# A change to a kernel

A Trainium2 kernel in raw Bass. Each change is traced through the code before it is run; then its result is given, and at the end why.

## The inputs

From the reference program:

~~~python
kernel_name = 'mk_gnn_preln_d2_gnn_r32_f0a046'
~~~

The reference program's inputs, by name, type and shape:

~~~text
x: float32 [3125, 128]
src: int32 [53125]
dst: int32 [53125]
L0_gnn_enc_w1: float32 [128, 128]
L0_gnn_enc_b1: float32 [128]
L0_gnn_enc_w2: float32 [128, 128]
L0_gnn_enc_b2: float32 [128]
L0_gnn_conv_w: float32 [5, 128, 128]
L0_gnn_gru_wih: float32 [384, 128]
L0_gnn_gru_whh: float32 [384, 128]
L0_gnn_gru_bih: float32 [384]
L0_gnn_gru_bhh: float32 [384]
L0_gnn_dec_w1: float32 [128, 128]
L0_gnn_dec_b1: float32 [128]
L0_gnn_dec_w2: float32 [128, 128]
L0_gnn_dec_b2: float32 [128]
L1_gnn_W1: float32 [256, 128]
L1_gnn_b1: float32 [256]
L1_gnn_W2: float32 [128, 256]
L1_gnn_b2: float32 [128]
~~~

## The kernel

This version passes the check below. Parts that the changes do not touch are left out, as marked.

~~~python
import concourse.bass as bass
from concourse import mybir
from contextlib import ExitStack
def gnn_kernel(nc, x, src, dst, enc_w1T, enc_b1, enc_w2T, enc_b2, conv_wT, gru_wihT, gru_whhT,
               gru_bih, gru_bhh, dec_w1T, dec_b1, dec_w2T, dec_b2, l1_w1T, l1_b1, l1_w2T, l1_b2, out):
    F32, F16, BF16, I32 = mybir.dt.float32, mybir.dt.float16, mybir.dt.bfloat16, mybir.dt.int32
    FP8 = mybir.dt.float8e3
    ALU, ACT, AX = mybir.AluOpType, mybir.ActivationFunctionType, mybir.AxisListType
    N, F = x.shape
    E = src.shape[0]
    L = conv_wT.shape[0]
    G = 3 * F
    HID = l1_w1T.shape[1]
    P = 125
    T = N // P
    assert T * P == N
    W = 9
    KW = 3
    PW = 116
    assert KW * PW * W >= N
    DP = KW * PW * W
    RL = 25
    NR = E // RL
    assert NR * RL == E
    SL = 2 * P
    TR = NR - SL // RL + 1
    NS = NR // P
    assert NS * P == NR
    LIMIT = 1000.0
    MAGIC = 12582912.0
    TC = 4
    CH = [(t, min(TC, T - t)) for t in range(0, T, TC)]
    NC = len(CH)
    S0 = 64.0
    S1 = 1024.0
    src_t, dst_t = src.tensor, dst.tensor
    table = nc.dram_tensor("edge_table", (TR, 2 * SL), I32, kind="Internal").ap()
    comb_dram = nc.dram_tensor("comb_scratch", (L, F, G), F32, kind="Internal").ap()
    ctx = ExitStack()
    with ctx:
        def sb(name, shape, dt):
            return ctx.enter_context(nc.sbuf_tensor(name, shape, dt))
        def sem(name):
            return ctx.enter_context(nc.semaphore(name))
        def carve(region, at, shape, dt):
            size = {F32: 4, I32: 4, F16: 2, BF16: 2}[dt]
            n = size
            for s in shape[1:]:
                n *= s
            v = region[0:shape[0], at:at + n].bitcast(dt)
            if len(shape) == 3:
                v = v.rearrange("p (a b) -> p a b", a=shape[1])
            if len(shape) == 4:
                v = v.rearrange("p (a b c) -> p a b c", a=shape[1], b=shape[2])
            return v
        AT = sb("AT", [128, T * DP], FP8)
        CT = sb("CT", [128, T * N + 3], FP8)
        HT = sb("HT", [128, N], F32)
        H16 = sb("H16", [128, 2, T, 2, F], F16)
        AT3 = AT[:, :].rearrange("p (t d) -> p t d", t=T)
        CT3 = CT[:, 0:T * N].rearrange("p (t s) -> p t s", t=T)
# ... lines 62 to 65 left out
        aggS = sb("aggS", [128, TC * P], F32)
        rS = sb("rS", [128, TC * P], F32)
        zS = sb("zS", [128, TC * P], F32)
        nS = sb("nS", [128, TC * P], F32)
        bias = sb("bias", [128, 16], F32)
# ... lines 71 to 74 left out
        deg = sb("deg", [128, T], F32)
        dinv = sb("dinv", [128, T], F32)
        dinvs = sb("dinvs", [128, T], F32)
        stat = sb("stat", [128, TC, 6], F32)
        mv = sb("mv", [128, T, 2], F32)
        lnsc = sb("lnsc", [128, T], F32)
# ... lines 81 to 83 left out
        mhalf = sb("mhalf", [128, T], F32)
        lnb = sb("lnb", [128, T], F32)
        X32 = H16[:, 1, :, :, :].rearrange("p t h f -> p (t h f)").bitcast(F32).rearrange("p (t f) -> p t f", t=T)
        (B_R, B_Z, B_HN, B_IN, B_E1, B_E2, B_D1, B_L1) = range(8)
        PS = [ctx.enter_context(nc.psum_tensor(f"PS{i}", [128, 512], F32)) for i in range(8)]
        o = [0]
        def early(shape, dt):
            size = {F32: 4, I32: 4, F16: 2, BF16: 2}[dt]
            n = size
            for s in shape[1:]:
                n *= s
            v = carve(CT, o[0], shape, dt)
            o[0] += (n + 31) // 32 * 32
            return v
# ... lines 98 to 112 left out
        WB = 4
        J = 2 * WB
# ... lines 115 to 117 left out
        NG = KW * WB // 2
# ... lines 119 to 127 left out
        def late(shape, dt):
            size = {F32: 4, I32: 4, F16: 2, BF16: 2}[dt]
            n = size
            for d in shape[1:]:
                n *= d
            v = carve(AT, p2[0], shape, dt)
            p2[0] += (n + 31) // 32 * 32
            return v
        w1 = late([128, HID], F32)
        w2 = late([128, HID // F, F], F32)
        l1b2 = late([128, F], F32)
        onesL = late([128, 128], F32)
        dinvB = late([128, N], F32)
        diagD = late([P, T, P], F32)
        U32 = late([P, T, F], F32)
        OUT = late([P, T, F], F32)
        V16 = H16[:, 0, :, :, :]
# ... lines 145 to 147 left out
        def spare(r, shape, dt):
            n = 2 if dt == F16 else 4
            for d in shape[1:]:
                n *= d
            v = carve((AT, CT)[r], gp[r], shape, dt)
            gp[r] += (n + 31) // 32 * 32
            return v
        gH, gA, gB, gD, gH1, gH2 = [spare(0, [128, N], F32) for _ in range(6)]
        gX, gU = [spare(1, [P, T, F], F32) for _ in range(2)]
        EC = E // T
# ... lines 158 to 164 left out
        AGG, RB, ZB, NB, IB, TB, CB = (0, 1), 2, 3, 4, 5, 6, 7
        NBLK = T * T
        NCG = (NBLK + 3) // 4
        CPS = 6
        SPOT = [12, 14, 16, 18, 20, 23]
        CHOST = [q for q in range(L * NC) if q < NC or q % NC]
        cgroups = lambda q: ([m for m in range(CPS * CHOST.index(q), CPS * CHOST.index(q) + CPS) if m < NCG]
                             if q in CHOST else [])
        s_tab = sem("s_tab"); s_samp = sem("s_samp"); s_idxl = sem("s_idxl")
# ... lines 174 to 184 left out
        s_S = sem("s_S"); s_agg = sem("s_agg"); s_gN = sem("s_gN"); s_gR = sem("s_gR"); s_gZ = sem("s_gZ")
# ... lines 186 to 189 left out
        s_x1 = sem("s_x1"); s_lsc = sem("s_lsc"); s_diagD = sem("s_diagD"); s_dB = sem("s_dB"); s_dBs = sem("s_dBs")
        s_u = sem("s_u"); s_uhl = sem("s_uhl"); s_1S = sem("s_1S"); s_1a = sem("s_1a"); s_1g = sem("s_1g")
        s_1h = sem("s_1h"); s_1p = sem("s_1p"); s_1hi = sem("s_1hi"); s_1lo = sem("s_1lo")
        s_2S = sem("s_2S"); s_2a = sem("s_2a"); s_2t = sem("s_2t"); s_2o = sem("s_2o"); s_onesL = sem("s_onesL")
        s_chk = sem("s_chk"); s_chksum = sem("s_chksum"); s_flag = sem("s_flag")
        g_x = sem("g_x"); g_w = sem("g_w"); g_mv = sem("g_mv"); g_rs = sem("g_rs"); g_ln = sem("g_ln")
        g_un = sem("g_un"); g_ut = sem("g_ut"); g_utc = sem("g_utc"); g_e1 = sem("g_e1"); g_e1s = sem("g_e1s")
# ... lines 197 to 205 left out
        def evac_block_group(eng, m):
            b0, nb = 4 * m, min(4, NBLK - 4 * m)
            eng.wait_ge(s_cfull, m + 1)
            if 4 * m + nb > T * (T - 1):
                eng.wait_ge(s_deg, T)
            if m < 2:
                eng.wait_ge(s_combst, 16)
            o_, i_ = CT[0:P, b0 * P:(b0 + nb) * P], PS[CB][0:P, 0:nb * P]
            if m % 2 == 0:
                nc.vector.tensor_copy(o_, i_, saturate=False).then_inc(s_cev[0], 1)
            else:
                nc.scalar.activation(o_, i_, ACT.Copy, saturate=False).then_inc(s_cev[1], 1)
        def general_vector(dve):
            n = [0]
            def link(ins):
                n[0] += 1
                ins.then_inc(g_chain, 1)
                dve.wait_ge(g_chain, n[0])
            def norm(k):
                for t in range(T):
                    link(nc.vector.bn_stats(stat[0:P, 0, :], gX[:, t, :]))
                    link(nc.vector.bn_aggr(mv[0:P, t, :], stat[0:P, 0, :]))
                nc.vector.tensor_scalar(mv[0:P, :, 1], mv[0:P, :, 1], 1e-5, None, ALU.add).then_inc(g_mv, 1)
                dve.wait_ge(g_rs, k + 1)
                nc.vector.scalar_tensor_tensor(lnb[0:P, :], mv[0:P, :, 0], -1.0, lnsc[0:P, :], ALU.mult, ALU.mult
                                               ).then_inc(g_ln, 1)
# ... lines 232 to 251 left out
            with dve.Fori(0, L) as l:
# ... lines 253 to 257 left out
                for c, (t0, nt) in enumerate(CH):
                    w = nt * P
                    H = gH[:, t0 * P:t0 * P + w]
# ... lines 261 to 306 left out
        def general_tensor(pe):
            def to_features(k):
                for c, (t0, nt) in enumerate(CH):
                    pe.wait_ge(g_un, k * T + t0 + nt)
                    if k * NC + c >= 1:
                        pe.wait_ge(g_utc, k * NC + c)
                    for j in range(nt):
                        last = nc.tensor.transpose(PS[TB][:, j * P:(j + 1) * P], gU[:, t0 + j, :], ident[0:P, 0:P])
                    last.then_inc(g_ut, 1)
# ... lines 316 to 324 left out
            with pe.Fori(0, L) as l:
                pe.wait_ge(g_cw, l * 16 + 16)
                pe.wait_ge(g_agg, l * 2 + 2)
                for c, (t0, nt) in enumerate(CH):
                    w = nt * P
                    H, A = gH[:, t0 * P:t0 * P + w], gA[:, t0 * P:t0 * P + w]
# ... lines 331 to 372 left out
            def normalized(k):
                act.wait_ge(g_ln, k + 1)
                if k:
                    act.wait_ge(g_ut, NC)
                for t in range(T):
                    nc.scalar.activation(gU[:, t, :], gX[:, t, :], ACT.Relu, bias=lnb[0:P, t:t + 1],
                                         scale=lnsc[0:P, t:t + 1]).then_inc(g_un, 1)
                for c, (t0, nt) in enumerate(CH):
                    act.wait_ge(g_ut, k * NC + c + 1)
                    nc.scalar.activation(gB[:, t0 * P:(t0 + nt) * P], PS[TB][:, 0:nt * P], ACT.Copy).then_inc(g_utc, 1)
# ... lines 383 to 450 left out
                def edge_loads(first):
                    with sp.Fori(0, T) as k:
                        sp.wait_ge(g_ebfree, first + k + 1)
                        sp.dma_start(ebuf[:, 0, :], src.rearrange("(k e) -> k e", e=EC)[bass.ds(k, 1), :]
                                     ).then_inc(g_eb, 16)
                        sp.dma_start(ebuf[:, 1, :], dst.rearrange("(k e) -> k e", e=EC)[bass.ds(k, 1), :]
                                     ).then_inc(g_eb, 16)
# ... lines 458 to 471 left out
        def _(pool):
            pool.memset(mhalf[:, :], -0.5).then_inc(s_mhalf, 1)
            pool.memset(ones, 1.0).then_inc(s_ones, 1)
            pool.memset(ident[:, :], 0.0).then_inc(s_id, 1)
            pool.wait_ge(s_id, 1)
            pool.affine_select(out=ident[:, :], in_=ident[:, :], compare_op=ALU.not_equal, fill=1.0,
                               base=0, pattern=[[-1, 128]], channel_multiplier=1).then_inc(s_id, 1)
# ... lines 479 to 484 left out
            pool.iota(iotaK, [[1, W * T], [0, J]], base=1, channel_multiplier=0,
                      allow_small_or_imprecise_dtypes=True).then_inc(s_iota, 1)
            pool.wait_ge(s_mhalf, 1)
            pool.wait_ge(s_mv, 1)
            pool.tensor_tensor(lnsc[0:P, :], mv[0:P, :, 1], mhalf[0:P, :], ALU.pow).then_inc(s_rs, 1)
            pool.wait_ge(s_idx, 1)
            pool.wait_ge(s_tab, 32)
            for k in range(KW):
                pool.indirect_dma_start(out=Gt[:, k, :], out_offset=None, in_=table[:, :],
                                        in_offset=bass.IndirectOffsetOnAxis(ap=idx[:, k:k + 1], axis=0)
                                        ).then_inc(s_gath[k], 16)
            for c, (t0, nt) in enumerate(CH):
                pool.wait_ge(s_ehi, c + 1)
                pool.tensor_tensor(H16[0:P, 0, t0:t0 + nt, 1, :],
                                   yS[0:P, 0:nt * F].rearrange("p (t f) -> p t f", t=nt),
                                   H16[0:P, 0, t0:t0 + nt, 0, :], ALU.subtract).then_inc(s_elo, 1)
            pool.wait_ge(s_mv, 2)
            pool.tensor_tensor(dinv[0:P, :], deg[0:P, :], mhalf[0:P, :], ALU.pow).then_inc(s_rs, 1)
            pool.tensor_tensor(lnsc[0:P, :], mv[0:P, :, 1], mhalf[0:P, :], ALU.pow).then_inc(s_rs, 1)
            pool.wait_ge(s_S, L * NC)
            pool.memset(onesL, 1.0).then_inc(s_onesL, 1)
            pool.wait_ge(s_flag, 1)
            with pool.If(pool.value_load(flag[0:1, 0:1], min_val=0, max_val=1000) > 0):
                for k in range(2):
                    pool.wait_ge(g_mv, k + 1)
                    pool.tensor_tensor(lnsc[0:P, :], mv[0:P, :, 1], mhalf[0:P, :], ALU.pow).then_inc(g_rs, 1)
                pool.wait_ge(g_deg, 1)
                pool.tensor_tensor(gD, gD, mhalf[:, 0:1].to_broadcast([128, N]), ALU.pow).then_inc(g_dinv, 1)
        @block.vector
        def _(dve):
            n = [0]
            def link(ins):
                n[0] += 1
                ins.then_inc(s_chain, 1)
                dve.wait_ge(s_chain, n[0])
            dve.wait_ge(s_x, 16)
            def norm_stats(t0, t1):
                for t in range(t0, t1):
                    last = nc.vector.bn_stats(stat[0:P, t - t0, :], X32[0:P, t, :])
                link(last)
                for t in range(t0, t1):
                    last = nc.vector.bn_aggr(mv[0:P, t, :], stat[0:P, t - t0, :])
                link(last)
            for t0, nt in CH:
                norm_stats(t0, t0 + nt)
            nc.vector.tensor_scalar(mv[0:P, :, 1], mv[0:P, :, 1], 1e-5, None, ALU.add).then_inc(s_mv, 1)
            dve.wait_ge(s_rs, 1)
            nc.vector.scalar_tensor_tensor(lnb[0:P, :], mv[0:P, :, 0], -1.0, lnsc[0:P, :], ALU.mult, ALU.mult
                                           ).then_inc(s_ln, 1)
# ... lines 534 to 569 left out
            link(nc.vector.scalar_tensor_tensor(tf, kf, 1.0, tf, ALU.is_ge, ALU.mult))
            nc.vector.scalar_tensor_tensor(kf, kf, float(W), tf, ALU.is_le, ALU.mult).then_inc(s_keys, 1)
            dve.wait_ge(s_ktr, 1)
            for c in range(2):
# ... lines 574 to 588 left out
            def decoded(c):
                t0, nt = CH[c]
                if c == 0:
                    dve.wait_ge(s_x2, 16)
                dve.wait_ge(s_d2, c + 1)
                y = yS[0:P, 0:nt * F].rearrange("p (t f) -> p t f", t=nt)
                nc.vector.tensor_tensor(y, PS[CB][0:P, 0:nt * F].rearrange("p (t f) -> p t f", t=nt),
                                        dec2b[0:P, :].unsqueeze(1).to_broadcast([P, nt, F]),
                                        ALU.add).then_inc(s_d2b, 1)
                dve.wait_ge(s_sg, c + 1)
                link(nc.vector.tensor_tensor(X32[0:P, t0:t0 + nt, :], X32[0:P, t0:t0 + nt, :], y, ALU.add))
                dve.sem_inc(s_x1, 1)
                norm_stats(t0, t0 + nt)
            def decoded_tail():
                decoded(NC - 1)
                dve.wait_ge(s_deg, T)
                link(nc.vector.tensor_reduce(chk[0:P, 0:1], deg[0:P, :], AX.X, ALU.add))
                nc.vector.tensor_scalar(deg[0:P, :], deg[0:P, :], 1.0, 1.0, ALU.add, ALU.max)
                nc.vector.tensor_scalar(mv[0:P, :, 1], mv[0:P, :, 1], 1e-5, None, ALU.add).then_inc(s_mv, 1)
                dve.wait_ge(s_rs, 3)
                nc.vector.tensor_scalar(dinvs[0:P, :], dinv[0:P, :], S0, None, ALU.mult)
                link(nc.vector.scalar_tensor_tensor(lnsc[0:P, :], dinv[0:P, :], S1, lnsc[0:P, :], ALU.mult, ALU.mult))
                nc.vector.scalar_tensor_tensor(lnb[0:P, :], mv[0:P, :, 0], -1.0, lnsc[0:P, :], ALU.mult, ALU.mult
                                               ).then_inc(s_lsc, 1)
                dve.wait_ge(s_S, L * NC)
                nc.vector.tensor_tensor(diagD, ident[0:P, 0:P].unsqueeze(1).to_broadcast([P, T, P]),
                                        dinv[0:P, :].unsqueeze(2).to_broadcast([P, T, P]),
                                        ALU.mult).then_inc(s_diagD, 1)
                for c, (t0, nt) in enumerate(CH):
                    dve.wait_ge(s_u, t0 + nt)
                    hi, lo = V16[0:P, t0:t0 + nt, 0, :], V16[0:P, t0:t0 + nt, 1, :]
                    link(nc.vector.tensor_copy(hi, U32[:, t0:t0 + nt, :]))
                    nc.vector.tensor_tensor(lo, U32[:, t0:t0 + nt, :], hi, ALU.subtract).then_inc(s_uhl, 1)
                dve.wait_ge(s_wts1, 48)
                dve.wait_ge(s_u, T)
                link(nc.vector.tensor_tensor(X32[0:P], X32[0:P], l1b2[0:P, :].unsqueeze(1).to_broadcast([P, T, F]),
                                             ALU.add))
                dve.wait_ge(s_dBs, NC)
                for c in range(NC + 2):
                    if c < NC:
                        n0, w = CH[c][0] * P, CH[c][1] * P
                        dve.wait_ge(s_1S, c + 1)
                        if c >= 1:
                            dve.wait_ge(s_1g, 2 * c)
                        nc.vector.scalar_tensor_tensor(aggS[:, 0:w], PS[AGG[c % 2]][:, 0:w], 1.0 / S1,
                                                       dinvB[:, n0:n0 + w], ALU.mult, ALU.mult).then_inc(s_1a, 1)
                    if c >= 2:
                        t0, nt = CH[c - 2]
                        dve.wait_ge(s_1hi, c - 1)
                        for j in range(nt):
                            last = nc.vector.scalar_tensor_tensor(
                                Z16[:, t0 + j, 1, :], PS[IB][0:P, j * F:j * F + F], dinvs[0:P, t0 + j:t0 + j + 1],
                                Z16[:, t0 + j, 0, :], ALU.mult, ALU.subtract)
                        last.then_inc(s_1lo, 1)
                link(nc.vector.tensor_reduce(chk[0:P, 2:3], Z16[:, :, 0, :], AX.XY, ALU.max, apply_absolute_value=True))
                nc.vector.tensor_scalar(chk[0:P, 2:3], chk[0:P, 2:3], LIMIT * S0, None, ALU.is_gt).then_inc(s_chk, 1)
                dve.wait_ge(s_chksum, 1)
                nc.vector.tensor_scalar(flag_f[:, 0:1], PS[RB][0:1, 0:1], float(E), None, ALU.not_equal)
                nc.vector.tensor_copy(flag_f[:, 1:2], PS[RB][0:1, 1:2])
                link(nc.vector.tensor_copy(flag_f[:, 2:3], PS[RB][0:1, 2:3]))
                link(nc.vector.tensor_reduce(flag_f[:, 3:4], flag_f[:, 0:3], AX.X, ALU.add))
                nc.vector.tensor_copy(flag[:, :], flag_f[:, 3:4]).then_inc(s_flag, 1)
                for c, (t0, nt) in enumerate(CH):
                    dve.wait_ge(s_2t, c + 1)
                    for j in range(nt):
                        last = nc.vector.scalar_tensor_tensor(
                            OUT[:, t0 + j, :], PS[TB][0:P, j * F:j * F + F], dinv[0:P, t0 + j:t0 + j + 1],
                            X32[0:P, t0 + j, :], ALU.mult, ALU.add)
                    last.then_inc(s_2o, 1)
            link(nc.vector.memset(chk[:, :], 0.0))
            dve.wait_ge(s_elo, NC)
            link(nc.vector.tensor_reduce(chk[:, 1:2], HT[:, :], AX.X, ALU.max, apply_absolute_value=True))
            link(nc.vector.tensor_scalar(chk[:, 1:2], chk[:, 1:2], LIMIT, None, ALU.is_gt))
            for l in range(L):
                for c in range(NC + 2):
# ... lines 664 to 668 left out
                    if 1 <= c <= NC:
                        n0, w = CH[c - 1][0] * P, CH[c - 1][1] * P
                        H = HT[:, n0:n0 + w]
                        dve.wait_ge(s_gN, q)
                        dve.wait_ge(s_r, q)
                        nc.vector.scalar_tensor_tensor(rS[:, 0:w], PS[NB][:, 0:w], bias[:, B_HN:B_HN + 1],
                                                       rS[:, 0:w], ALU.add, ALU.mult).then_inc(s_t1, 1)
                        dve.wait_ge(s_t1, q)
                        dve.wait_ge(s_gI, q)
                        nc.vector.tensor_tensor(rS[:, 0:w], PS[IB][:, 0:w], rS[:, 0:w], ALU.add).then_inc(s_t2, 1)
                    if c >= 2 and l < L - 1:
                        t0, nt = CH[c - 2]
                        dve.wait_ge(s_hi, q - 1)
                        nc.vector.scalar_tensor_tensor(
                            H16[0:P, (l + 1) % 2, t0:t0 + nt, 1, :],
                            PS[TB][0:P, 0:nt * F].rearrange("p (t f) -> p t f", t=nt), S0,
                            H16[0:P, (l + 1) % 2, t0:t0 + nt, 0, :], ALU.mult, ALU.subtract).then_inc(s_lo, 1)
                    if 1 <= c <= NC:
                        dve.wait_ge(s_n, q)
# ... lines 688 to 691 left out
                            link(last)
                            last = nc.vector.tensor_scalar(H, H, 0.0, None, ALU.max)
                        last.then_inc(s_h, 1)
                    if l == L - 1 and c >= 3:
                        decoded(c - 3)
            decoded_tail()
            dve.wait_ge(s_flag, 1)
            with dve.If(dve.value_load(flag[0:1, 0:1], min_val=0, max_val=1000) > 0):
                general_vector(dve)
        @block.tensor
        def _(pe):
# ... lines 703 to 766 left out
            def aggregate(bank, w, n0, adj, halves, c, groups=(), loops=False, ready=None, between=None):
                m = list(groups)
                for t in range(T):
                    if between is not None and t % TC == 0:
                        between(t // TC)
                    if ready is not None and t % TC == 0:
                        pe.wait_ge(*ready(t // TC))
                    for h in range(2):
                        last = nc.tensor.matmul(PS[bank][:, 0:w], halves[0:P, t, h, :], adj[0:P, t, n0:n0 + w],
                                                start=(t == 0 and h == 0), stop=(t == T - 1 and h == 1 and not loops))
                    if m and t in SPOT:
                        block_group(m.pop(0))
                if loops:
                    t0, nt = CH[c]
                    for j in range(nt):
                        for h in range(2):
                            last = nc.tensor.matmul(PS[bank][:, j * P:(j + 1) * P], halves[0:P, t0 + j, h, :],
                                                    ident16[0:P, 0:P], start=False, stop=(j == nt - 1 and h == 1))
                return last
            def block_group(m):
                if m >= 1:
                    pe.wait_ge(s_cev[(m - 1) % 2], (m - 1) // 2 + 1)
                b0, nb = 4 * m, min(4, NBLK - 4 * m)
                for j in range(nb):
                    tr, tc = divmod(b0 + j, T)
                    last = nc.tensor.matmul(PS[CB][0:P, j * P:(j + 1) * P], AT3[0:P, tc, tr * P:(tr + 1) * P],
                                            ident16[0:P, 0:P], start=True, stop=True)
                last.then_inc(s_cfull, 1)
            def gates(l, q, c):
                n0, w = CH[c][0] * P, CH[c][1] * P
                H = HT[:, n0:n0 + w]
                cl = comb[:, l % 2, :]
                pe.wait_ge(s_r, q) if q else None
                nc.tensor.matmul(PS[RB][:, 0:w], whh[:, 0:F], H, start=True, stop=False)
                pe.wait_ge(s_z, q) if q else None
                nc.tensor.matmul(PS[ZB][:, 0:w], whh[:, F:2 * F], H, start=True, stop=False)
                pe.wait_ge(s_t1, q) if q else None
                nc.tensor.matmul(PS[NB][:, 0:w], whh[:, 2 * F:G], H, start=True, stop=True).then_inc(s_gN, 1)
                pe.wait_ge(s_agg, q + 1)
                if c == 0:
                    pe.wait_ge(s_comb[l % 2], 16 * (l // 2 + 1))
                nc.tensor.matmul(PS[RB][:, 0:w], cl[:, 0:F], aggS[:, 0:w], start=False, stop=True).then_inc(s_gR, 1)
                nc.tensor.matmul(PS[ZB][:, 0:w], cl[:, F:2 * F], aggS[:, 0:w], start=False, stop=True).then_inc(s_gZ, 1)
                pe.wait_ge(s_t2, q) if q else None
                nc.tensor.matmul(PS[IB][:, 0:w], cl[:, 2 * F:G], aggS[:, 0:w], start=True, stop=True).then_inc(s_gI, 1)
            def decode1(c):
                n0, w = CH[c][0] * P, CH[c][1] * P
                pe.wait_ge(s_h, (L - 1) * NC + c + 1)
                if c == 0:
                    pe.wait_ge(s_lo, (L - 1) * NC)
                else:
                    pe.wait_ge(s_d1s, c)
                nc.tensor.matmul(PS[TB][:, 0:w], dec1[:, :], HT[:, n0:n0 + w], start=True, stop=True).then_inc(s_d1, 1)
            def decode2(c):
                t0, nt = CH[c]
                pe.wait_ge(s_d1s, c + 1)
                if c == 0:
                    pe.wait_ge(s_cev[0], (NCG + 1) // 2)
                    pe.wait_ge(s_cev[1], NCG // 2)
                else:
                    pe.wait_ge(s_d2b, c)
                for j in range(nt):
                    last = nc.tensor.matmul(PS[CB][0:P, j * F:(j + 1) * F], HT[:, (t0 + j) * P:(t0 + j + 1) * P],
                                            dec2[:, :], start=True, stop=True)
                last.then_inc(s_d2, 1)
            pe.wait_ge(s_winfree, NG + PW // WB * NG)
            pe.wait_ge(s_elo, NC)
            pe.wait_ge(s_id16, 1)
            def state_back(l, c):
                t0, nt = CH[c]
                q = l * NC + c
                pe.wait_ge(s_h, q + 1)
                if q >= 1:
                    pe.wait_ge(s_lo, q)
                for j in range(nt):
                    last = nc.tensor.transpose(PS[TB][0:P, j * F:(j + 1) * F],
                                               HT[:, (t0 + j) * P:(t0 + j + 1) * P], ident[:, :])
                last.then_inc(s_tr, 1)
            def last_chunks(l):
                def step(g):
                    if g == 3:
                        gates(l, (l + 1) * NC - 1, NC - 1)
                    if g == NC - 2:
                        state_back(l, NC - 2)
                    if g == NC - 1:
                        state_back(l, NC - 1)
                return step
            for l in range(L):
                for c in range(NC + (2 if l == L - 1 else 0)):
                    q = l * NC + c
                    if c < NC:
                        n0, w = CH[c][0] * P, CH[c][1] * P
                        if q >= 2:
                            pe.wait_ge(s_agg, q - 1)
                        ready = between = None
                        if c == 0 and l >= 1:
                            ready = lambda g: (s_lo, (l - 1) * NC + g + 1)
                            between = last_chunks(l - 1)
                        aggregate(AGG[q % 2], w, n0, AT3, H16[:, l % 2], c, cgroups(q), ready=ready,
                                  between=between).then_inc(s_S, 1)
                    if 1 <= c <= NC:
                        gates(l, q - 1, c - 1)
                    if 2 <= c and l < L - 1:
                        state_back(l, c - 2)
                    if l == L - 1:
                        if c >= 2:
                            decode1(c - 2)
                        if c >= 3:
                            decode2(c - 3)
            decode2(NC - 1)
            pe.wait_ge(s_onesL, 1)
            pe.wait_ge(s_diagD, 1)
            for c, (t0, nt) in enumerate(CH):
                if c >= 2:
                    pe.wait_ge(s_dBs, c - 1)
                nc.tensor.matmul(PS[RB + c % 2][:, 0:nt * P], onesL[0:P, :],
                                 diagD[:, t0:t0 + nt, :].rearrange("p a b -> p (a b)"),
                                 start=True, stop=True).then_inc(s_dB, 1)
            pe.wait_ge(s_wts1, 48)
            pe.wait_ge(s_dBs, NC)
            for c in range(NC + 2):
                if c < NC:
                    n0, w = CH[c][0] * P, CH[c][1] * P
                    if c >= 2:
                        pe.wait_ge(s_1a, c - 1)
                    aggregate(AGG[c % 2], w, n0, CT3, V16, c, loops=True,
                              ready=(lambda g: (s_uhl, g + 1)) if c == 0 else None).then_inc(s_1S, 1)
                if 1 <= c <= NC:
                    w = CH[c - 1][1] * P
                    pe.wait_ge(s_1a, c)
                    if c >= 2:
                        pe.wait_ge(s_1h, 2 * (c - 1))
                    for k in range(HID // F):
                        nc.tensor.matmul(PS[RB + k][:, 0:w], w1[:, k * F:(k + 1) * F], aggS[:, 0:w],
                                         start=True, stop=True).then_inc(s_1g, 1)
                if c >= 2:
                    nt = CH[c - 2][1]
                    pe.wait_ge(s_1h, 2 * (c - 1))
                    if c >= 3:
                        pe.wait_ge(s_1lo, c - 2)
                    for j in range(nt):
                        for k in range(HID // F):
                            last = nc.tensor.matmul(PS[IB][0:P, j * F:(j + 1) * F],
                                                    (rS, zS)[k][:, j * P:(j + 1) * P], w2[:, k, :],
                                                    start=(k == 0), stop=(k == 1))
                    last.then_inc(s_1p, 1)
            for c in range(NC + 1):
                if c == 2:
                    pe.wait_ge(s_chk, 1)
                    nc.tensor.matmul(PS[RB][0:1, 0:3], onesL[:, 0:1], chk[:, 0:3], start=True, stop=True
                                     ).then_inc(s_chksum, 1)
                if c < NC:
                    n0, w = CH[c][0] * P, CH[c][1] * P
                    if c >= 2:
                        pe.wait_ge(s_2a, c - 1)
                    aggregate(AGG[c % 2], w, n0, CT3, Z16, c, loops=True,
                              ready=(lambda g: (s_1lo, g + 1)) if c == 0 else None).then_inc(s_2S, 1)
                if c >= 1:
                    nt = CH[c - 1][1]
                    pe.wait_ge(s_2a, c)
                    if c >= 2:
                        pe.wait_ge(s_2o, c - 1)
                    for j in range(nt):
                        last = nc.tensor.transpose(PS[TB][0:P, j * F:(j + 1) * F], aggS[:, j * P:(j + 1) * P],
                                                   ident[:, :])
                    last.then_inc(s_2t, 1)
            pe.wait_ge(s_flag, 1)
            with pe.If(pe.value_load(flag[0:1, 0:1], min_val=0, max_val=1000) > 0):
                general_tensor(pe)
        @block.scalar
        def _(act):
            def decode_sig(c):
                nt = CH[c][1]
                act.wait_ge(s_d2b, c + 1)
                nc.scalar.activation(yS[0:P, 0:nt * F], yS[0:P, 0:nt * F], ACT.Sigmoid).then_inc(s_sg, 1)
            ndeg = [0]
            def degree(t):
                if ndeg[0] == 0:
                    act.wait_ge(s_combst, 16)
                else:
                    act.wait_ge(s_deg, ndeg[0])
                ndeg[0] += 1
                nc.scalar.activation(CT3[0:P, T - 1, :], AT3[0:P, t, 0:N], ACT.Copy, saturate=False,
                                     accum_out=deg[0:P, t:t + 1]).then_inc(s_deg, 1)
            act.wait_ge(s_ln, 1)
            for t in range(T):
                nc.scalar.activation(X32[0:P, t, :], X32[0:P, t, :], ACT.Relu, bias=lnb[0:P, t:t + 1],
                                     scale=lnsc[0:P, t:t + 1]).then_inc(s_xn, 1)
            act.wait_ge(s_wts, 14 * 16)
            for s in range(NC + 3):
                if s < NC:
                    w = CH[s][1] * P
                    act.wait_ge(s_eX, s + 1)
                    if s >= 1:
                        act.wait_ge(s_e1, s)
                    nc.scalar.activation(aggS[:, 0:w], PS[5][:, 0:w], ACT.Copy).then_inc(s_eXs, 1)
                if 1 <= s <= NC:
                    w = CH[s - 1][1] * P
# ... lines 965 to 997 left out
            for l in range(L):
                for c in range(NC + 2):
# ... lines 1000 to 1025 left out
                    if c >= 2 and l < L - 1:
                        t0, nt = CH[c - 2]
                        act.wait_ge(s_tr, q - 1)
                        nc.scalar.activation(H16[0:P, (l + 1) % 2, t0:t0 + nt, 0, :],
                                             PS[TB][0:P, 0:nt * F].rearrange("p (t f) -> p t f", t=nt),
                                             ACT.Copy, scale=S0).then_inc(s_hi, 1)
                    if 1 <= c <= NC:
                        act.wait_ge(s_t2, q)
# ... lines 1034 to 1039 left out
                                             ).then_inc(s_d1s, 1)
                    if l == L - 1 and c >= 3:
                        decode_sig(c - 3)
            decode_sig(NC - 1)
            act.wait_ge(s_lsc, 1)
            for t in range(T):
                nc.scalar.activation(U32[:, t, :], X32[0:P, t, :], ACT.Relu, bias=lnb[0:P, t:t + 1],
                                     scale=lnsc[0:P, t:t + 1]).then_inc(s_u, 1)
            for c, (t0, nt) in enumerate(CH):
                act.wait_ge(s_dB, c + 1)
                nc.scalar.activation(dinvB[:, t0 * P:(t0 + nt) * P], PS[RB + c % 2][:, 0:nt * P], ACT.Copy
                                     ).then_inc(s_dBs, 1)
            for c in range(1, NC + 2):
                if c <= NC:
                    w = CH[c - 1][1] * P
                    for k in range(HID // F):
                        act.wait_ge(s_1g, 2 * (c - 1) + k + 1)
                        if c >= 2:
                            act.wait_ge(s_1p, c - 1)
                        nc.scalar.activation((rS, zS)[k][:, 0:w], PS[RB + k][:, 0:w], ACT.Relu,
                                             bias=bias[:, B_L1 + k:B_L1 + k + 1]).then_inc(s_1h, 1)
                if c >= 1 and c <= NC:
                    t0, nt = CH[c - 1]
                    act.wait_ge(s_1p, c)
                    for j in range(nt):
                        last = nc.scalar.activation(Z16[:, t0 + j, 0, :], PS[IB][0:P, j * F:j * F + F], ACT.Copy,
                                                    scale=dinvs[0:P, t0 + j:t0 + j + 1])
                    last.then_inc(s_1hi, 1)
            for c in range(NC):
                w = CH[c][1] * P
                act.wait_ge(s_2S, c + 1)
                if c >= 1:
                    act.wait_ge(s_2t, c)
                nc.scalar.activation(aggS[:, 0:w], PS[AGG[c % 2]][:, 0:w], ACT.Copy, scale=1.0 / S0
                                     ).then_inc(s_2a, 1)
            act.wait_ge(s_flag, 1)
            with act.If(act.value_load(flag[0:1, 0:1], min_val=0, max_val=1000) > 0):
                general_scalar(act)
_IN = ['x', 'src', 'dst', 'enc_w1T', 'enc_b1', 'enc_w2T', 'enc_b2', 'conv_wT', 'gru_wihT', 'gru_whhT',
       'gru_bih', 'gru_bhh', 'dec_w1T', 'dec_b1', 'dec_w2T', 'dec_b2', 'l1_w1T', 'l1_b1', 'l1_w2T', 'l1_b2']
def layout(inputs):
# ... lines 1081 to 1085 left out
    H = g('gru_whh').shape[1]
# ... lines 1087 to 1098 left out
def kernel(**inputs):
    import numpy as np
    import concourse.bacc as bacc
    from concourse.bass_utils import run_bass_kernel_spmd
    nc = bacc.Bacc("TRN2", target_bir_lowering=False, num_devices=1)
    arrays = layout(inputs)
    args = [nc.dram_tensor(f"in_{n}", arrays[n].shape, mybir.dt.from_np(arrays[n].dtype),
                           kind="ExternalInput").ap() for n in _IN]
    out = nc.dram_tensor("out", inputs['x'].shape, mybir.dt.float32, kind="ExternalOutput").ap()
    gnn_kernel(nc, *args, out)
    r = run_bass_kernel_spmd(nc, [{f"in_{n}": arrays[n] for n in _IN}], core_ids=[0])
    return np.asarray(r.results[0]["out"])
~~~

## The check

Each version is built for the chip and then run in the instruction-level simulator with its race detector on. The run must end, and the outputs must be finite and agree with the reference within bounds. A version can fail by a data race, a semaphore race, a deadlock, NaN or inf, wrong values, a read of memory that it has not written, or a refusal by the build. The simulator fills memory that was never written with NaN and refuses most reads of bytes that still belong to an earlier tile. The race detector takes semaphore waits and drains, with what follows from them, as order. Queue order serves between TensorE's matmuls and transposes, except in the row-tile case below; on another engine it does not order a compute instruction's write after an earlier compute instruction's read, whatever the distance. It also counts as data races, when nothing orders them, two engines on one PSUM bank and 32-partition quadrant, reads included; two matmuls from different row tiles of one tiling mode into one bank and quadrant; and two Pool instructions in which different Q7 cores both read or both write the same 16 partitions, the cores being counted from each operand's start partition. A wait on an engine's compute instruction covers its earlier compute instructions. Most reads of SBUF or PSUM bytes last written under another tensor's name are refused, padding included.

## Change 1, to the kernel above

~~~diff
--- before.py
+++ after.py
@@ -165,9 +165,9 @@
         AGG, RB, ZB, NB, IB, TB, CB = (0, 1), 2, 3, 4, 5, 6, 7
         NBLK = T * T
         NCG = (NBLK + 3) // 4
-        CPS = 6
-        SPOT = [12, 14, 16, 18, 20, 23]
-        CHOST = [q for q in range(L * NC) if q < NC or q % NC]
+        CPS = 7
+        SPOT = [10, 12, 14, 16, 18, 20, 23]
+        CHOST = [q for q in range(L * NC) if (q == 0 or q % NC) and q % NC < NC - 1]
         cgroups = lambda q: ([m for m in range(CPS * CHOST.index(q), CPS * CHOST.index(q) + CPS) if m < NCG]
                              if q in CHOST else [])
         s_tab = sem("s_tab"); s_samp = sem("s_samp"); s_idxl = sem("s_idxl")
@@ -190,7 +190,7 @@
         s_x1 = sem("s_x1"); s_lsc = sem("s_lsc"); s_diagD = sem("s_diagD"); s_dB = sem("s_dB"); s_dBs = sem("s_dBs")
         s_u = sem("s_u"); s_uhl = sem("s_uhl"); s_1S = sem("s_1S"); s_1a = sem("s_1a"); s_1g = sem("s_1g")
         s_1h = sem("s_1h"); s_1p = sem("s_1p"); s_1hi = sem("s_1hi"); s_1lo = sem("s_1lo")
-        s_2S = sem("s_2S"); s_2a = sem("s_2a"); s_2t = sem("s_2t"); s_2o = sem("s_2o"); s_onesL = sem("s_onesL")
+        s_2S = sem("s_2S"); s_2a = sem("s_2a"); s_2t = sem("s_2t"); s_2o = sem("s_2o"); s_onesL = sem("s_onesL"); s_uh = sem("s_uh")
         s_chk = sem("s_chk"); s_chksum = sem("s_chksum"); s_flag = sem("s_flag")
         g_x = sem("g_x"); g_w = sem("g_w"); g_mv = sem("g_mv"); g_rs = sem("g_rs"); g_ln = sem("g_ln")
         g_un = sem("g_un"); g_ut = sem("g_ut"); g_utc = sem("g_utc"); g_e1 = sem("g_e1"); g_e1s = sem("g_e1s")
@@ -500,9 +500,20 @@
                                    H16[0:P, 0, t0:t0 + nt, 0, :], ALU.subtract).then_inc(s_elo, 1)
             pool.wait_ge(s_mv, 2)
             pool.tensor_tensor(dinv[0:P, :], deg[0:P, :], mhalf[0:P, :], ALU.pow).then_inc(s_rs, 1)
-            pool.tensor_tensor(lnsc[0:P, :], mv[0:P, :, 1], mhalf[0:P, :], ALU.pow).then_inc(s_rs, 1)
-            pool.wait_ge(s_S, L * NC)
-            pool.memset(onesL, 1.0).then_inc(s_onesL, 1)
+            for c in range(NC + 2):
+                if c < NC:
+                    t0, nt = CH[c]
+                    pool.wait_ge(s_mv, 3 + c)
+                    pool.tensor_tensor(lnsc[0:P, t0:t0 + nt], mv[0:P, t0:t0 + nt, 1], mhalf[0:P, 0:nt], ALU.pow
+                                       ).then_inc(s_rs, 1)
+                if c == NC - 3:
+                    pool.wait_ge(s_S, L * NC)
+                    pool.memset(onesL, 1.0).then_inc(s_onesL, 1)
+                for h in [c - (NC - 3)] if NC - 3 <= c < NC else range(3, NC) if c == NC else []:
+                    t0, nt = CH[h]
+                    pool.wait_ge(s_uh, h + 1)
+                    pool.tensor_tensor(V16[0:P, t0:t0 + nt, 1, :], U32[:, t0:t0 + nt, :],
+                                       V16[0:P, t0:t0 + nt, 0, :], ALU.subtract).then_inc(s_uhl, 1)
             pool.wait_ge(s_flag, 1)
             with pool.If(pool.value_load(flag[0:1, 0:1], min_val=0, max_val=1000) > 0):
                 for k in range(2):
@@ -597,40 +608,44 @@
                                         ALU.add).then_inc(s_d2b, 1)
                 dve.wait_ge(s_sg, c + 1)
                 link(nc.vector.tensor_tensor(X32[0:P, t0:t0 + nt, :], X32[0:P, t0:t0 + nt, :], y, ALU.add))
-                dve.sem_inc(s_x1, 1)
                 norm_stats(t0, t0 + nt)
-            def decoded_tail():
-                decoded(NC - 1)
+                nc.vector.tensor_scalar(mv[0:P, t0:t0 + nt, 1], mv[0:P, t0:t0 + nt, 1], 1e-5, None, ALU.add
+                                        ).then_inc(s_mv, 1)
+                dve.wait_ge(s_rs, 2 + c + 1)
+                sc = lnsc[0:P, t0:t0 + nt]
+                link(nc.vector.scalar_tensor_tensor(sc, dinv[0:P, t0:t0 + nt], S1, sc, ALU.mult, ALU.mult))
+                nc.vector.scalar_tensor_tensor(lnb[0:P, t0:t0 + nt], mv[0:P, t0:t0 + nt, 0], -1.0, sc,
+                                               ALU.mult, ALU.mult).then_inc(s_lsc, 1)
+            def degrees():
                 dve.wait_ge(s_deg, T)
                 link(nc.vector.tensor_reduce(chk[0:P, 0:1], deg[0:P, :], AX.X, ALU.add))
-                nc.vector.tensor_scalar(deg[0:P, :], deg[0:P, :], 1.0, 1.0, ALU.add, ALU.max)
-                nc.vector.tensor_scalar(mv[0:P, :, 1], mv[0:P, :, 1], 1e-5, None, ALU.add).then_inc(s_mv, 1)
-                dve.wait_ge(s_rs, 3)
-                nc.vector.tensor_scalar(dinvs[0:P, :], dinv[0:P, :], S0, None, ALU.mult)
-                link(nc.vector.scalar_tensor_tensor(lnsc[0:P, :], dinv[0:P, :], S1, lnsc[0:P, :], ALU.mult, ALU.mult))
-                nc.vector.scalar_tensor_tensor(lnb[0:P, :], mv[0:P, :, 0], -1.0, lnsc[0:P, :], ALU.mult, ALU.mult
-                                               ).then_inc(s_lsc, 1)
-                dve.wait_ge(s_S, L * NC)
+                nc.vector.tensor_scalar(deg[0:P, :], deg[0:P, :], 1.0, 1.0, ALU.add, ALU.max).then_inc(s_mv, 1)
+                dve.wait_ge(s_rs, 2)
+                link(nc.vector.tensor_scalar(dinvs[0:P, :], dinv[0:P, :], S0, None, ALU.mult))
+            def high_half(c):
+                t0, nt = CH[c]
+                dve.wait_ge(s_u, t0 + nt)
+                nc.vector.tensor_copy(V16[0:P, t0:t0 + nt, 0, :], U32[:, t0:t0 + nt, :]).then_inc(s_uh, 1)
+            def decoded_tail():
+                high_half(1)
+                decoded(NC - 1)
+                for c in range(2, NC):
+                    high_half(c)
                 nc.vector.tensor_tensor(diagD, ident[0:P, 0:P].unsqueeze(1).to_broadcast([P, T, P]),
                                         dinv[0:P, :].unsqueeze(2).to_broadcast([P, T, P]),
                                         ALU.mult).then_inc(s_diagD, 1)
-                for c, (t0, nt) in enumerate(CH):
-                    dve.wait_ge(s_u, t0 + nt)
-                    hi, lo = V16[0:P, t0:t0 + nt, 0, :], V16[0:P, t0:t0 + nt, 1, :]
-                    link(nc.vector.tensor_copy(hi, U32[:, t0:t0 + nt, :]))
-                    nc.vector.tensor_tensor(lo, U32[:, t0:t0 + nt, :], hi, ALU.subtract).then_inc(s_uhl, 1)
                 dve.wait_ge(s_wts1, 48)
                 dve.wait_ge(s_u, T)
                 link(nc.vector.tensor_tensor(X32[0:P], X32[0:P], l1b2[0:P, :].unsqueeze(1).to_broadcast([P, T, F]),
                                              ALU.add))
-                dve.wait_ge(s_dBs, NC)
                 for c in range(NC + 2):
                     if c < NC:
                         n0, w = CH[c][0] * P, CH[c][1] * P
                         dve.wait_ge(s_1S, c + 1)
+                        dve.wait_ge(s_dBs, c + 1)
                         if c >= 1:
                             dve.wait_ge(s_1g, 2 * c)
-                        nc.vector.scalar_tensor_tensor(aggS[:, 0:w], PS[AGG[c % 2]][:, 0:w], 1.0 / S1,
+                        nc.vector.scalar_tensor_tensor(aggS[:, 0:w], PS[AGG[(c + 1) % 2]][:, 0:w], 1.0 / S1,
                                                        dinvB[:, n0:n0 + w], ALU.mult, ALU.mult).then_inc(s_1a, 1)
                     if c >= 2:
                         t0, nt = CH[c - 2]
@@ -692,7 +707,11 @@
                             link(last)
                             last = nc.vector.tensor_scalar(H, H, 0.0, None, ALU.max)
                         last.then_inc(s_h, 1)
+                    if l == L - 1 and c == 0:
+                        degrees()
                     if l == L - 1 and c >= 3:
+                        if c == NC + 1:
+                            high_half(0)
                         decoded(c - 3)
             decoded_tail()
             dve.wait_ge(s_flag, 1)
@@ -844,15 +863,15 @@
                 last.then_inc(s_tr, 1)
             def last_chunks(l):
                 def step(g):
-                    if g == 3:
+                    if g == 2:
                         gates(l, (l + 1) * NC - 1, NC - 1)
+                    if g == NC - 3:
+                        state_back(l, NC - 2)
                     if g == NC - 2:
-                        state_back(l, NC - 2)
-                    if g == NC - 1:
                         state_back(l, NC - 1)
                 return step
             for l in range(L):
-                for c in range(NC + (2 if l == L - 1 else 0)):
+                for c in range(NC + (l == L - 1)):
                     q = l * NC + c
                     if c < NC:
                         n0, w = CH[c][0] * P, CH[c][1] * P
@@ -869,47 +888,70 @@
                     if 2 <= c and l < L - 1:
                         state_back(l, c - 2)
                     if l == L - 1:
-                        if c >= 2:
+                        if 2 <= c <= NC:
                             decode1(c - 2)
-                        if c >= 3:
+                        if 3 <= c <= NC:
                             decode2(c - 3)
-            decode2(NC - 1)
-            pe.wait_ge(s_onesL, 1)
-            pe.wait_ge(s_diagD, 1)
-            for c, (t0, nt) in enumerate(CH):
+            def last_decodes(g):
+                if g == 1:
+                    decode1(NC - 1)
+                    decode2(NC - 2)
+                if g == 2:
+                    decode2(NC - 1)
+            def column_scales():
+                pe.wait_ge(s_onesL, 1)
+                pe.wait_ge(s_diagD, 1)
+                for c, (t0, nt) in enumerate(CH):
+                    if c >= 2:
+                        pe.wait_ge(s_dBs, c - 1)
+                    nc.tensor.matmul(PS[RB + c % 2][:, 0:nt * P], onesL[0:P, :],
+                                     diagD[:, t0:t0 + nt, :].rearrange("p a b -> p (a b)"),
+                                     start=True, stop=True).then_inc(s_dB, 1)
+            def expand(c):
+                w = CH[c][1] * P
+                pe.wait_ge(s_1a, c + 1)
+                if c == 0:
+                    pe.wait_ge(s_wts1, 48)
+                    pe.wait_ge(s_dBs, NC)
+                else:
+                    pe.wait_ge(s_1h, 2 * c)
+                for k in range(HID // F):
+                    nc.tensor.matmul(PS[RB + k][:, 0:w], w1[:, k * F:(k + 1) * F], aggS[:, 0:w],
+                                     start=True, stop=True).then_inc(s_1g, 1)
+            def project(c):
+                nt = CH[c][1]
+                pe.wait_ge(s_1h, 2 * (c + 1))
+                if c >= 1:
+                    pe.wait_ge(s_1lo, c)
+                for j in range(nt):
+                    for k in range(HID // F):
+                        last = nc.tensor.matmul(PS[IB][0:P, j * F:(j + 1) * F],
+                                                (rS, zS)[k][:, j * P:(j + 1) * P], w2[:, k, :],
+                                                start=(k == 0), stop=(k == 1))
+                last.then_inc(s_1p, 1)
+            def last_projections(g):
+                if g == 1:
+                    expand(NC - 1)
+                if g == 2:
+                    project(NC - 2)
+                if g == 4:
+                    project(NC - 1)
+            pe.wait_ge(s_agg, L * NC - 1)
+            for c in range(NC):
+                n0, w = CH[c][0] * P, CH[c][1] * P
                 if c >= 2:
-                    pe.wait_ge(s_dBs, c - 1)
-                nc.tensor.matmul(PS[RB + c % 2][:, 0:nt * P], onesL[0:P, :],
-                                 diagD[:, t0:t0 + nt, :].rearrange("p a b -> p (a b)"),
-                                 start=True, stop=True).then_inc(s_dB, 1)
-            pe.wait_ge(s_wts1, 48)
-            pe.wait_ge(s_dBs, NC)
-            for c in range(NC + 2):
-                if c < NC:
-                    n0, w = CH[c][0] * P, CH[c][1] * P
-                    if c >= 2:
-                        pe.wait_ge(s_1a, c - 1)
-                    aggregate(AGG[c % 2], w, n0, CT3, V16, c, loops=True,
-                              ready=(lambda g: (s_uhl, g + 1)) if c == 0 else None).then_inc(s_1S, 1)
-                if 1 <= c <= NC:
-                    w = CH[c - 1][1] * P
-                    pe.wait_ge(s_1a, c)
-                    if c >= 2:
-                        pe.wait_ge(s_1h, 2 * (c - 1))
-                    for k in range(HID // F):
-                        nc.tensor.matmul(PS[RB + k][:, 0:w], w1[:, k * F:(k + 1) * F], aggS[:, 0:w],
-                                         start=True, stop=True).then_inc(s_1g, 1)
+                    pe.wait_ge(s_1a, c - 1)
+                if c == 1:
+                    pe.wait_ge(s_agg, L * NC)
+                aggregate(AGG[(c + 1) % 2], w, n0, CT3, V16, c, loops=True,
+                          ready=(lambda g: (s_uhl, g + 1)) if c == 0 else None,
+                          between=last_decodes if c == 0 else None).then_inc(s_1S, 1)
+                if c == 0:
+                    column_scales()
+                if c >= 1:
+                    expand(c - 1)
                 if c >= 2:
-                    nt = CH[c - 2][1]
-                    pe.wait_ge(s_1h, 2 * (c - 1))
-                    if c >= 3:
-                        pe.wait_ge(s_1lo, c - 2)
-                    for j in range(nt):
-                        for k in range(HID // F):
-                            last = nc.tensor.matmul(PS[IB][0:P, j * F:(j + 1) * F],
-                                                    (rS, zS)[k][:, j * P:(j + 1) * P], w2[:, k, :],
-                                                    start=(k == 0), stop=(k == 1))
-                    last.then_inc(s_1p, 1)
+                    project(c - 2)
             for c in range(NC + 1):
                 if c == 2:
                     pe.wait_ge(s_chk, 1)
@@ -917,10 +959,13 @@
                                      ).then_inc(s_chksum, 1)
                 if c < NC:
                     n0, w = CH[c][0] * P, CH[c][1] * P
-                    if c >= 2:
+                    if c < 2:
+                        pe.wait_ge(s_1a, NC - 1 + c)
+                    else:
                         pe.wait_ge(s_2a, c - 1)
                     aggregate(AGG[c % 2], w, n0, CT3, Z16, c, loops=True,
-                              ready=(lambda g: (s_1lo, g + 1)) if c == 0 else None).then_inc(s_2S, 1)
+                              ready=(lambda g: (s_1lo, g + 1)) if c == 0 else None,
+                              between=last_projections if c == 0 else None).then_inc(s_2S, 1)
                 if c >= 1:
                     nt = CH[c - 1][1]
                     pe.wait_ge(s_2a, c)
@@ -948,6 +993,14 @@
                 ndeg[0] += 1
                 nc.scalar.activation(CT3[0:P, T - 1, :], AT3[0:P, t, 0:N], ACT.Copy, saturate=False,
                                      accum_out=deg[0:P, t:t + 1]).then_inc(s_deg, 1)
+            def second_input(c):
+                t0, nt = CH[c]
+                if c == 0:
+                    act.wait_ge(s_S, L * NC)
+                act.wait_ge(s_lsc, c + 1)
+                for t in range(t0, t0 + nt):
+                    nc.scalar.activation(U32[:, t, :], X32[0:P, t, :], ACT.Relu, bias=lnb[0:P, t:t + 1],
+                                         scale=lnsc[0:P, t:t + 1]).then_inc(s_u, 1)
             act.wait_ge(s_ln, 1)
             for t in range(T):
                 nc.scalar.activation(X32[0:P, t, :], X32[0:P, t, :], ACT.Relu, bias=lnb[0:P, t:t + 1],
@@ -1040,11 +1093,11 @@
                                              ).then_inc(s_d1s, 1)
                     if l == L - 1 and c >= 3:
                         decode_sig(c - 3)
+                    if l == L - 1 and c >= NC:
+                        second_input(c - NC)
             decode_sig(NC - 1)
-            act.wait_ge(s_lsc, 1)
-            for t in range(T):
-                nc.scalar.activation(U32[:, t, :], X32[0:P, t, :], ACT.Relu, bias=lnb[0:P, t:t + 1],
-                                     scale=lnsc[0:P, t:t + 1]).then_inc(s_u, 1)
+            for c in range(2, NC):
+                second_input(c)
             for c, (t0, nt) in enumerate(CH):
                 act.wait_ge(s_dB, c + 1)
                 nc.scalar.activation(dinvB[:, t0 * P:(t0 + nt) * P], PS[RB + c % 2][:, 0:nt * P], ACT.Copy
~~~

### Trace

1. The diff, hunk by hunk.
- `CPS`, `SPOT`, `CHOST`: seven block groups per host, with different hosts (bank CB, AT, CT).
- New semaphore `s_uh`.
- Pool: one loop interleaves `lnsc` per chunk, `onesL` and the low half of V16 (`s_mv`, `s_rs`, `s_uhl`).
- Vector: per-chunk statistics, scale and bias in `decoded`; new `degrees` and `high_half`; `s_x1` increment dropped; AGG parity flipped; `s_dBs` waited per chunk.
- Vector loop: `degrees` at c 0 and `high_half(0)` at c NC+1 of the last layer.
- PE: `last_chunks` one group earlier; last decodes, `column_scales`, `expand` and `project` moved into or between aggregations.
- Second Z16 pass: new AGG waits, projections between groups.
- Scalar: `second_input` per chunk writes U32.

2. Sizes. DP = 3*116*9 = 3132 bounds N, and SPOT reaches 23, so T is 24 or 25. `T * N + 3` gives 78128 for T=25, a multiple of 4, and 72003 for T=24. With T=25, 3125 also needs PW=116, since 112*27=3024 is short. So T=25, N=3125, NC=7, chunks of 4 and a last one of 1. NCG = 157. The old 6 per host needs 27 hosts from 7+6(L-1), so L is at least 5. X32 lies in H16 half 1 while the last layer reads half (L-1)%2, so L is odd; L=5 is taken.

3. Are all 157 groups hosted, and early enough? New hosts: layer 0 has q=0..5 (6), later layers c=1..5 (5 each), 26 in total; 23 are needed. Host index 22 is layer 4, c=2 (indices 21..25 are c=1..5). `decode2(0)` runs at c=3 and waits `s_cev[0]` >= 79 and `s_cev[1]` >= 78, after group 156 was issued at c=2. It would have been a cycle had the last host been c=4; with NC=7 it is not. q=7,14,21,28 host nothing, so `last_chunks` never mixes with groups. The evacuation calls stand in lines left out.

4. `last_chunks`: gates at g=2, `state_back(5)` at g=4, `state_back(6)` at g=5. Before the aggregation, chunks 0..4 were sent back, enough for `ready(4)` (5 chunks). `ready(5)` needs chunk 5, issued at g=4; `ready(6)` needs chunk 6, issued at g=5. Each is issued before its wait.

5. `s_mv` and `s_rs`. Initial 1 and 1. `degrees` makes `s_mv` 2; Pool writes dinv, `s_rs` 2. `decoded(c)` makes 3+c; Pool answers with `s_rs` 3+c, and Vector waits `2 + c + 1`. At c=6: 9 and 9. The mv, lnsc and lnb slices are disjoint between chunks. `link` separates the scale write from the lnb read.

6. Can `degrees` block at layer 4, c=0? It waits `s_deg` 25. Groups with 4m+nb > 600 start at m=150, host index 21, c=1 of layer 4; the evacuation there needed the same count. The `degree` calls are left out. The printed waits show no cycle, only a slightly earlier demand.

7. Do the decodes, Pool, Vector and Scalar form a ring? PE's loop ends at c=7 with gates(6), decode1(5), decode2(4).
- PE then waits `s_uhl` 1 at g=0. Scalar at c=7 does decode_sig(4), then `second_input(0)`, whose `s_S` 35 was produced at c=6. Vector at c=8 does `high_half(0)` before `decoded(5)`. Pool at c=4 has `s_mv` 7 from `decoded(4)`, sets onesL and subtracts chunk 0. The wait is met.
- g=1: decode1(6) and decode2(5) come before `ready(1)`. `decoded(5)` gives `s_mv` 8, Scalar c=8 does decode_sig(5) and `second_input(1)`, Vector's tail does `high_half(1)`; `s_uhl` 2.
- g=2: decode2(6) first; `decoded(6)` gives `s_mv` 9, Pool c=6 handles h=2. Then chunks 3..6 follow.
The ring opens at each trip.

8. Overlays. U32 lies in AT. Its first write follows `s_S` 35, which covers the PE reads of AT including block groups; degree reads are covered through `degrees` and `s_lsc`. V16 is half 0, read by layer 4; high halves follow `s_u`, hence `s_S`. X32 is linked before `s_lsc`. diagD lost its own `s_S` wait, but `high_half` stands ahead of it on Vector. The low half on Pool uses f32 and f16 operands in SBUF as the earlier `s_elo` subtraction does; it waits `s_uh`, so `s_uhl` covers both halves.

9. AGG banks. Last layer: q=33 uses AGG[1], q=34 uses AGG[0]. V pass c=0 uses AGG[1] after `s_agg` 34; c=1 uses AGG[0] after 35; Vector reads `(c + 1) % 2`. Z pass c=0 uses AGG[0], last used by V chunk 5, waiting `s_1a` 6; c=1 waits 7. The Trainium skill's PSUM page makes same bank and quadrant access by two engines an error, and these waits keep them apart. Interleaved `start=True` matmuls go to other banks than the open sum, so no written bits of that sum are cleared.

10. RB and ZB. `column_scales` waits diagD, after `decoded(6)`, so the last gate reads are over; `s_dBs` c-1 guards reuse. `expand(0)` waits `s_dBs` 7. aggS: Vector c waits `s_1g` 2c, for expand(c-1).

11. V to Z tail. The loop leaves expand(5) and project(4) issued. Z c=0 waits `s_1a` 6, which needs `s_1g` 10 from expand(4). g=1: expand(6) waits `s_1a` 7, needing `s_1g` 12, met. g=2: project(5) waits `s_1lo` 5, fed by project(4). g=4: project(6) waits `s_1h` 14 and `s_1lo` 6, fed by project(5). `ready(6)` waits `s_1lo` 7 after that. IB is rewritten only after `s_1lo`. Z16's placement is left out; it was already written while V16 was aggregated.

12. `s_x1` has no printed waiter; lines left out cannot be settled. CB between groups and decodes is guarded by `s_cev` and then `s_d2b`.

13. Weighing: no fault followed from the printed lines. The riskiest new access is PE's read of V16 chunk g inside the first aggregation, with decodes pending; `pe.wait_ge(*ready(t // TC))` on `s_uhl`, after `between`, closes it. Residual risk is the degree and evacuation placement left out. The forecast is a pass.

Verdict before the run: it passes the check (chance of passing: 83 in 100).

### Result

The version passed the check.

## Why change 1 passed

A near version deadlocked:

~~~text
DeadlockException: Deadlock detected!
simulate(): machine quiescent with 55 timeline(s) still parked — deadlock:
  core 0 I-1281: parked on SemWait { wait: SyncWait { sync_type: semaphore, id: 167, ant_name: Some("s_d2"), wait_mode: sem_ge_imm, wait_value: Some(6), wait_reg: None }, receive_overhead_ns: 7 }
  core 0 I-274: parked on SemWait { wait: SyncWait { sync_type: semaphore, id: 121, ant_name: Some("s_mv"), wait_mode: sem_ge_imm, wait_value: Some(8), wait_reg: None }, receive_overhead_ns: 35 }
[cut]
~~~

From that version to this one:

~~~diff
--- before.py
+++ after.py
@@ -501,14 +501,18 @@
             pool.wait_ge(s_mv, 2)
             pool.tensor_tensor(dinv[0:P, :], deg[0:P, :], mhalf[0:P, :], ALU.pow).then_inc(s_rs, 1)
-            for c, (t0, nt) in enumerate(CH):
-                pool.wait_ge(s_mv, 3 + c)
-                pool.tensor_tensor(lnsc[0:P, t0:t0 + nt], mv[0:P, t0:t0 + nt, 1], mhalf[0:P, 0:nt], ALU.pow
-                                   ).then_inc(s_rs, 1)
-            pool.wait_ge(s_S, L * NC)
-            pool.memset(onesL, 1.0).then_inc(s_onesL, 1)
-            for c, (t0, nt) in enumerate(CH):
-                pool.wait_ge(s_uh, c + 1)
-                pool.tensor_tensor(V16[0:P, t0:t0 + nt, 1, :], U32[:, t0:t0 + nt, :], V16[0:P, t0:t0 + nt, 0, :],
-                                   ALU.subtract).then_inc(s_uhl, 1)
+            for c in range(NC + 2):
+                if c < NC:
+                    t0, nt = CH[c]
+                    pool.wait_ge(s_mv, 3 + c)
+                    pool.tensor_tensor(lnsc[0:P, t0:t0 + nt], mv[0:P, t0:t0 + nt, 1], mhalf[0:P, 0:nt], ALU.pow
+                                       ).then_inc(s_rs, 1)
+                if c == NC - 3:
+                    pool.wait_ge(s_S, L * NC)
+                    pool.memset(onesL, 1.0).then_inc(s_onesL, 1)
+                for h in [c - (NC - 3)] if NC - 3 <= c < NC else range(3, NC) if c == NC else []:
+                    t0, nt = CH[h]
+                    pool.wait_ge(s_uh, h + 1)
+                    pool.tensor_tensor(V16[0:P, t0:t0 + nt, 1, :], U32[:, t0:t0 + nt, :],
+                                       V16[0:P, t0:t0 + nt, 0, :], ALU.subtract).then_inc(s_uhl, 1)
             pool.wait_ge(s_flag, 1)
             with pool.If(pool.value_load(flag[0:1, 0:1], min_val=0, max_val=1000) > 0):
~~~

The risk was a ring through Pool, Vector and PE. With NC = 7, the first `CT3` aggregation runs `last_decodes(0)`, which does nothing, then waits `s_uhl` 1. Only after that does `last_decodes(1)` issue `decode2(NC - 2)`, the sixth `s_d2` increment. So Pool's chunk 0 subtraction must not need `decoded(5)`.

The Pool loop keeps this right. At c = 4 it waits `s_mv` 7, which `decoded(4)` gives. Then `if c == NC - 3:` waits `s_S`, and `[c - (NC - 3)]` yields h = 0, whose `s_uh` 1 comes from `high_half(0)`, placed ahead of `decoded(5)`. `s_uhl` becomes 1 and PE goes on. Chunk 1 follows at c = 5 once `decoded(5)` has made `s_mv` 8.

The near version ran all the `lnsc` powers first. Its message fits: I-274, likely Pool, is parked on `s_mv` 8, and I-1281, likely Vector in `decoded(5)`, on `s_d2` 6. PE, likely parked on `s_uhl` 1 (cut from the message), stood before `decode2(5)`. The deciding rule comes from the code: a wait holds everything behind it on its engine, so a producer queued behind a wait that depends on it never runs.

On a chip. No chip run of this version is shown, and a pass in the simulator leaves that open.

The trace in hindsight. The forecast was right. Step 7 decided it: it follows PE's g = 0 wait to Pool at c = 4 with `s_mv` 7, and then opens g = 1 and g = 2 in turn, which is the ring that the near version closed. Step 13 names the same `s_uhl` read as the riskiest access. Recounted and agreeing: 157 groups over 23 of 26 hosts, `s_cev` 79 and 78, `s_mv` 9, `s_1g` 10 and 12. L = 5 in step 2 agrees with the printed inputs: `L0_gnn_conv_w` is [5, 128, 128] and `L = conv_wT.shape[0]`. Step 6 and step 12 rest on left-out lines (`degree` calls, waiters of `s_x1`), and step 11 on the unseen place of `Z16`. The pass settles those doubts for the check.

To carry over. When work is moved between the waits of an aggregation that consumes a pipeline's output, walk each engine's queue chunk by chunk. Check that the helper engine delivers chunk 0 before it waits for statistics of chunks whose producers stand behind the consumer's first wait.
